# A change to a kernel

A Trainium2 kernel in Tile for eight cores. Each change is traced through the code before it is run; then its result is given, and at the end why.

## The inputs

From the reference program:

~~~python
kernel_name = 'mk_seq_preln_d1_jaxref_r8_d16aee'
_drawn_inputs = setup_float32
def setup_float32(seed: int=0):
    np.random.seed(seed)
    _w = jnp.asarray
    def _L0_attn_setup():
        import jax, jax.numpy as jnp
        import numpy as np
        LN_EPS = 1e-05
        def _phi(x):
            return jax.nn.elu(x) + 1.0
        key = jax.random.key(0)
        ks = jax.random.split(key, 5)
        B, N, D = (4, 1024, 128)
        s = 1.0 / np.sqrt(D)
        return {'H': jax.random.normal(ks[0], (B, N, D), dtype=jnp.float32), 'W_qkv': jax.random.normal(ks[1], (3 * D, D), dtype=jnp.float32) * s, 'b_qkv': jax.random.normal(ks[2], (3 * D,), dtype=jnp.float32) * 0.01, 'W_proj': jax.random.normal(ks[3], (D, D), dtype=jnp.float32) * s, 'b_proj': jax.random.normal(ks[4], (D,), dtype=jnp.float32) * 0.01, 'gamma': jnp.ones((D,), dtype=jnp.float32), 'beta': jnp.zeros((D,), dtype=jnp.float32)}
    _L0_attn_in = _L0_attn_setup()
    def _L0_ffn_setup():
        import jax, jax.numpy as jnp
        import numpy as np
        D_MODEL = 128
        HIDDEN = 512
        N_EXPERTS = 8
        TOP_K = 2
        key = jax.random.key(0)
        k_x, k_r, k_w1, k_w2 = jax.random.split(key, 4)
        x = jax.random.normal(k_x, (2, 128, D_MODEL), dtype=jnp.float32)
        Wr = jax.random.normal(k_r, (D_MODEL, N_EXPERTS), dtype=jnp.float32) * 0.02
        W1 = jax.random.normal(k_w1, (N_EXPERTS, D_MODEL, HIDDEN), dtype=jnp.float32) * 0.02
        W2 = jax.random.normal(k_w2, (N_EXPERTS, HIDDEN, D_MODEL), dtype=jnp.float32) * 0.02
        return {'x': x, 'Wr': Wr, 'W1': W1, 'W2': W2}
    _L0_ffn_in = _L0_ffn_setup()
    _d = {'L0_attn_H': _L0_attn_in['H'], 'L0_attn_W_qkv': _L0_attn_in['W_qkv'], 'L0_attn_b_qkv': _L0_attn_in['b_qkv'], 'L0_attn_W_proj': _L0_attn_in['W_proj'], 'L0_attn_b_proj': _L0_attn_in['b_proj'], 'L0_attn_gamma': _L0_attn_in['gamma'], 'L0_attn_beta': _L0_attn_in['beta'], 'L0_ffn_Wr': _L0_ffn_in['Wr'], 'L0_ffn_W1': _L0_ffn_in['W1'], 'L0_ffn_W2': _L0_ffn_in['W2']}
    _x0 = _d['L0_attn_H']
    _d['L0_attn_H'] = jax.random.normal(jax.random.fold_in(jax.random.key(0), 1), (16, 256, 128), dtype=_x0.dtype)
    del _x0
    return _d
def setup_float32(seed=0):
    import zlib
    import numpy as np
    out = dict(_drawn_inputs(seed))
    spreads = {'L0_attn_gamma': (1.0, 0.2), 'L0_attn_beta': (0.0, 0.1)}
    factors = {'L0_ffn_Wr': 4.756, 'L0_ffn_W1': 4.547, 'L0_ffn_W2': 4.492}
    for name, (base, spread) in spreads.items():
        noise = np.random.default_rng([zlib.crc32(name.encode()), seed]).standard_normal(out[name].shape)
        drawn = base * np.exp(spread * noise) if base else spread * noise
        out[name] = jnp.asarray(drawn.astype(out[name].dtype))
    for name, factor in factors.items():
        out[name] = (out[name] * factor).astype(out[name].dtype)
    return out
def setup_inputs():
    return {k: jnp.asarray(v).astype(jnp.bfloat16) for k, v in setup_float32(0).items()}
~~~

## The kernel

This version passes the check below.

~~~python
import numpy as np
import ml_dtypes
import concourse.tile as tile
import concourse.bass as bass
from concourse import mybir
from concourse.libnrt import PhysicalAddress, get_dma_mask_from_physical, logical_to_physical_core_id
BF = mybir.dt.bfloat16
F32 = mybir.dt.float32
F16 = mybir.dt.float16
I32 = mybir.dt.int32
ALU = mybir.AluOpType
ACT = mybir.ActivationFunctionType
AX = mybir.AxisListType
ET = mybir.EngineType
GROUP = [list(range(8))]
NS = 960
BIG = 12582912.0
def input_shard_spec():
    return {"L0_attn_H": (("core_a", "core_b", "hbm"), None, None)}
def _consts():
    p = np.arange(128)
    ident = np.eye(128)
    cen = ident - 1.0 / 128
    ltri = p[:, None] < p[None, :]
    h_row = p // 8
    h_col = (p // 8 % 4) * 4 + p // 32
    m = h_row[:, None] == h_col[None]
    e = np.arange(8)
    ehx = np.tile(np.concatenate([np.tile(e / 2.0, 4), -0.25 * np.ones(8)])[None], (128, 1))
    cb = np.concatenate([ident, cen, m, ltri, ehx], 1).astype(ml_dtypes.bfloat16)
    sel = np.zeros((128, 128))
    sel[p, p // 64 * 64 + p % 2 * 32 + p % 64 // 2] = 1
    sel = sel.astype(ml_dtypes.bfloat16)
    mha = (p // 8 % 4)[:, None] == np.arange(4)[None]
    slot = p[:, None] + 128 * np.arange(8)[None]
    k = np.arange(7)
    row = np.concatenate([
        64 + 64 * e,
        [0], np.full(8, -BIG - 1),
        (k[:, None] + 6 - e[None]).ravel(),
    ])
    cf = np.concatenate([mha, slot, np.tile(row[None], (128, 1))], 1).astype(np.float32)
    return cb, sel, cf
def kernel(tc, ins, outs):
    nc = tc.nc
    H, Wqkv, bqkv = ins["L0_attn_H"], ins["L0_attn_W_qkv"], ins["L0_attn_b_qkv"]
    Wp, bp = ins["L0_attn_W_proj"], ins["L0_attn_b_proj"]
    gamma, beta = ins["L0_attn_gamma"], ins["L0_attn_beta"]
    Wr, W1, W2 = ins["L0_ffn_Wr"], ins["L0_ffn_W1"], ins["L0_ffn_W2"]
    out = outs[0]
    V, S, G, PE = nc.vector, nc.scalar, nc.gpsimd, nc.tensor
    cb_np, sel_np, cf_np = _consts()
    cbd = nc.inline_tensor(cb_np, name="cbd")
    seld = nc.inline_tensor(sel_np, name="seld")
    cfd = nc.inline_tensor(cf_np, name="cfd")
    with (
        tc.sbuf_pool(name="sb", bufs=1) as sb,
        tc.manual_schedule(engines={ET.PE, ET.SP, ET.Activation, ET.DVE, ET.Pool}),
    ):
        def T(shape, dt, name):
            return sb.tile(shape, dt, name=name)
        S.preload_act_table_set("natural_log_exp_and_others")
        h_sb = T([128, 4, 128], BF, "h_sb")
        for b in range(2):
            nc.sync.dma_start(out=h_sb[b * 64:(b + 1) * 64], in_=H[b].rearrange("(t r) d -> r t d", t=4))
        cb = T([128, 552], BF, "cb")
        nc.sync.dma_start(out=cb[:], in_=cbd[:, :])
        wq_sb = T([128, 3, 128], BF, "wq_sb")
        nc.sync.dma_start(out=wq_sb[:], in_=Wqkv[:, :].rearrange("(s p) c -> p s c", p=128))
        wp_sb = T([128, 128], BF, "wp_sb")
        nc.sync.dma_start(out=wp_sb[:], in_=Wp[:, :])
        wr_sb = T([128, 8], BF, "wr_sb")
        nc.sync.dma_start(out=wr_sb[:], in_=Wr[:, :])
        ga_c = T([128, 1], BF, "ga_c")
        nc.sync.dma_start(out=ga_c[:], in_=gamma[:, None])
        cf = T([128, 85], F32, "cf")
        nc.sync.dma_start(out=cf[:], in_=cfd[:, :])
        be_b = T([128, 128], BF, "be_b")
        nc.sync.dma_start(out=be_b[:], in_=beta[None, :].to_broadcast([128, 128]))
        bp_c = T([128, 1], BF, "bp_c")
        nc.sync.dma_start(out=bp_c[:], in_=bp[:, None])
        be_c = T([128, 1], BF, "be_c")
        nc.sync.dma_start(out=be_c[:], in_=beta[:, None])
        ga_b = T([128, 128], BF, "ga_b")
        nc.sync.dma_start(out=ga_b[:], in_=gamma[None, :].to_broadcast([128, 128]))
        wall = T([128, 2, 8, 512], BF, "wall")
        wo = T([128, 7, 2, 512], BF, "wo")
        sel = T([128, 2, 2, 32], BF, "sel")
        for e, f in ((0, 4), (4, 8)):
            nc.sync.dma_start(out=wall[:, 0, e:f], in_=W1[e:f].rearrange("e p c -> p e c"))
        nc.sync.dma_start(out=sel[:], in_=seld[:, :].rearrange("p (a b c) -> p a b c", a=2, b=2))
        for e, f in ((0, 4), (4, 8)):
            nc.sync.dma_start(out=wall[:, 1, e:f].rearrange("p e (c d) -> p (e c) d", c=4), in_=W2[e:f].rearrange("e (c p) d -> p (e c) d", p=128))
        bqz = T([128, 384], BF, "bqz")
        V.memset(bqz[:], 0.0)
        zw = T([128, 512], BF, "zw")
        V.memset(zw[:], 0.0)
        V.memset(bqz[0:2, 0:256], 1.0)
        onesq = T([128, 128], BF, "onesq")
        V.memset(onesq[:], 1.0)
        ones16 = T([128, 128], F16, "ones16")
        V.memset(ones16[:], 1.0)
        vx = T([128, 4, 132], BF, "vx")
        V.memset(vx[:, :, 128:132], 1.0)
        lg = T([128, 4, 9], F32, "lg")
        V.memset(lg[:], -3e38)
        rst = T([128, 4, 9], F32, "rst")
        V.memset(rst[:], 0.0)
        V.memset(rst[:, :, 0:1], -3e38)
        eps = T([128, 1], F32, "eps")
        V.memset(eps[:], 1e-5)
        mone = T([128, 1], F32, "mone")
        V.memset(mone[:], -1.0)
        mo = T([128, 9], F32, "mo")
        V.memset(mo[:], 7.0)
        xg = T([128, 1024], BF, "xg")
        ysl = T([128, 8, 128], BF, "ysl")
        V.memset(ysl[64:128, 7], 0.0)
        every = [T([128, 8, 256], BF, f"every{a}") for a in range(2)]
        G.dma_start(out=bqz[0:1, 256:384].rearrange("o (hb ha v) -> o hb ha v", hb=4, ha=4),
                    in_=bqkv[256:384].rearrange("(ha hb v) -> hb ha v", hb=4, ha=4)[None])
        G.dma_start(out=bqz[0:1, 0:256], in_=bqkv[None, 0:256])
        ioi = T([128, NS], I32, "ioi")
        G.iota(ioi[:], pattern=[[1, NS]], base=0, channel_multiplier=0)
        iof = T([128, NS], F16, "iof")
        G.tensor_copy(iof[:], ioi[:])
        ident, cen, mask, ltri, ehx = cb[:, 0:128], cb[:, 128:256], cb[:, 256:384], cb[:, 384:512], cb[:, 512:552]
        mha, slot = cf[:, 0:4], cf[:, 4:12]
        thr8, soff, k56 = cf[:, 12:20], cf[:, 20:29], cf[:, 29:85].rearrange("p (k e) -> p k e", k=7)
        pid = nc.partition_id(engines=[ET.SP, ET.Activation, ET.Pool])
        with tc.psum_pool(name="ps", bufs=1) as ps:
            def warm(n, tag, cols=256):
                wm = ps.tile([128, 512], F32, name=f"wm{nc.next_id()}", tag=tag)
                for _ in range(n):
                    PE.matmul(wm[:, 0:cols], lhsT=zw[:, 0:128], rhs=zw[:, 0:cols], start=True, stop=True)
            warm(13, "b1")
            HT_ps = ps.tile([128, 512], BF, name="HT_ps", tag="b2")
            for t in range(4):
                PE.transpose(HT_ps[:, t * 128:(t + 1) * 128], h_sb[:, t], ident)
            k_ps = [ps.tile([128, 2, 128], F32, name=f"k_ps{i}", tag=f"b{6 + i}") for i in range(2)]
            for i in range(2):
                PE.matmul(k_ps[i][:], lhsT=onesq[:], rhs=bqz[:, 128:256].unsqueeze(1).to_broadcast([128, 2, 128]), start=True, stop=False)
            wT_ps = ps.tile([128, 384], BF, name="wT_ps", tag="b1")
            for s in range(3):
                PE.transpose(wT_ps[:, s * 128:(s + 1) * 128], wq_sb[:, s], ident)
            wpz = T([128, 4, 128], BF, "wpz")
            wpv = wp_sb[:].rearrange("e (it ig i2 v) -> e it i2 ig v", it=2, ig=4, i2=2)
            def expand(eng, k):
                o, i = wpz[:, k].rearrange("p (a b c) -> p a b c", a=4, b=4), wpv[:, k // 2, k % 2].unsqueeze(2).to_broadcast([128, 4, 4, 8])
                eng.tensor_copy(o, i)
            st1 = T([128, 4, 6], F32, "st1")
            mv1 = T([128, 4, 2], F32, "mv1")
            r1 = T([128, 4], F32, "r1")
            xn = T([128, 4, 128], BF, "xn")
            for i in range(2):
                sl = slice(2 * i, 2 * i + 2)
                for t in (2 * i, 2 * i + 1):
                    V.bn_stats(st1[:, t], h_sb[:, t])
                for t in (2 * i, 2 * i + 1):
                    V.bn_aggr(mv1[:, t], st1[:, t])
                S.activation(r1[:, sl], mv1[:, sl, 1], ACT.Ln, bias=1e-5)
                S.activation(r1[:, sl], r1[:, sl], ACT.Exp, scale=-0.5)
            for k in range(4):
                expand(G, k)
            HT = T([128, 512], BF, "HT")
            for t in range(4):
                V.tensor_scalar(xn[:, t], h_sb[:, t], mv1[:, t, 0:1], r1[:, t:t + 1], op0=ALU.subtract, op1=ALU.mult)
            wT = T([128, 384], BF, "wT")
            S.copy(wT[:, 0:256], wT_ps[:, 0:256])
            S.copy(
                wT[:, 256:384].rearrange("p (hb ha v) -> p ha hb v", hb=4, ha=4),
                wT_ps[:, 256:384].rearrange("p (ha hb v) -> p ha hb v", hb=4, ha=4),
            )
            wc_ps = ps.tile([128, 8], F32, name="wc_ps", tag="b4")
            PE.matmul(wc_ps[:], lhsT=cen, rhs=wr_sb[:], start=True, stop=True)
            wrc = T([128, 8], F32, "wrc")
            S.copy(wrc[:], wc_ps[:])
            wz1_ps = ps.tile([128, 4, 128], F32, name="wz1_ps", tag="b0")
            wzb = T([128, 4, 128], BF, "wzb")
            gaf = T([128, 1], F32, "gaf")
            G.tensor_copy(gaf[:], ga_c[:])
            gm9 = T([128, 9], F32, "gm9")
            G.tensor_scalar(gm9[:, 8:9], gaf[:], 1.0 / 128, None, op0=ALU.mult)
            G.tensor_scalar(gm9[:, 0:8], wrc[:], gaf[:], None, op0=ALU.mult)
            gmb = T([128, 9], BF, "gmb")
            G.tensor_copy(gmb[:], gm9[:])
            gml = T([128, 9], BF, "gml")
            G.tensor_tensor(gml[:], gm9[:], gmb[:], op=ALU.subtract)
            wrh = T([128, 8], BF, "wrh")
            G.tensor_copy(wrh[:], wrc[:])
            wrl = T([128, 8], BF, "wrl")
            G.tensor_tensor(wrl[:], wrc[:], wrh[:], op=ALU.subtract)
            q1 = T([128, 4], F32, "q1")
            G.tensor_scalar(q1[:], r1[:], 1.0, None, op0=ALU.add)
            xT_ps = [ps.tile([128, 256], BF, name=f"xT_ps{i}", tag=f"b{5 - i}") for i in range(2)]
            xT = T([128, 512], BF, "xT")
            for t in range(2):
                PE.transpose(xT_ps[0][:, t * 128:(t + 1) * 128], xn[:, t], ident)
            for k in range(4):
                PE.matmul(wz1_ps[:, k], lhsT=wpz[:, k], rhs=cen, start=True, stop=True)
            for t in range(2):
                PE.transpose(xT_ps[1][:, t * 128:(t + 1) * 128], xn[:, 2 + t], ident)
            S.copy(xT[:, 0:256], xT_ps[0][:])
            V.tensor_copy(xT[:, 256:512], xT_ps[1][:])
            S.copy(wzb[:], wz1_ps[:])
            ek = T([128, 4, 128], BF, "ek")
            kk = T([128, 4, 128], BF, "kk")
            for t in range(4):
                PE.matmul(k_ps[t // 2][:, t % 2], lhsT=xT[:, t * 128:(t + 1) * 128], rhs=wT[:, 128:256], start=False, stop=t % 2 == 1)
            xv = xT[:].rearrange("p (t b r i) -> p b i t r", t=4, b=2, r=4)
            q_ps = [ps.tile([128, 256], F32, name=f"q_ps{b}", tag=f"b{1 - b}") for b in range(2)]
            for b in range(2):
                PE.matmul(q_ps[b][:], lhsT=bqz[:, 0:128], rhs=onesq[:].unsqueeze(1).to_broadcast([128, 2, 128]), start=True, stop=False)
                PE.matmul(q_ps[b][:], lhsT=wT[:, 0:128], rhs=xv[:, b], start=False, stop=True)
            R_ps = ps.tile([128, 9], F32, name="R_ps", tag="b4")
            PE.matmul(R_ps[:], lhsT=cen, rhs=gmb[:], start=True, stop=False)
            PE.matmul(R_ps[:], lhsT=cen, rhs=gml[:], start=False, stop=True)
            Rf = T([128, 9], F32, "Rf")
            Rb = T([128, 9], BF, "Rb")
            Rl = T([128, 9], BF, "Rl")
            v_ps = ps.tile([128, 4, 128], F32, name="v_ps", tag="b3")
            PE.matmul(v_ps[:], lhsT=onesq[:], rhs=bqz[:, 256:384].unsqueeze(1).to_broadcast([128, 4, 128]), start=True, stop=False)
            for t in range(4):
                PE.matmul(v_ps[:, t], lhsT=xT[:, t * 128:(t + 1) * 128], rhs=wT[:, 256:384], start=False, stop=t == 3)
            bsum = T([128, 1], F32, "bsum")
            V.tensor_reduce(bsum[:], be_b[:], axis=AX.X, op=ALU.add)
            wz1 = T([128, 4, 4, 128], BF, "wz1")
            wz3 = T([128, 4, 2, 4, 9], BF, "wz3")
            def masked(dst, src, ha):
                V.tensor_scalar(dst[:, ha], src, mha[:, ha:ha + 1], None, op0=ALU.mult)
            masked(wz1, wzb[:], 2)
            eqq = T([128, 512], BF, "eqq")
            qT = T([128, 512], BF, "qT")
            for i in range(2):
                sl = slice(2 * i, 2 * i + 2)
                S.activation(ek[:, sl], k_ps[i][:], ACT.Exp, bias=-1.0)
                V.scalar_tensor_tensor(kk[:, sl], k_ps[i][:], 1.0, ek[:, sl], op0=ALU.max, op1=ALU.min)
            for b in range(2):
                sl = slice(b * 256, b * 256 + 256)
                S.activation(eqq[:, sl], q_ps[b][:], ACT.Exp, bias=-1.0)
            S.copy(vx[:, :, 0:128], v_ps[:])
            S.copy(Rf[:], R_ps[:])
            S.copy(Rb[:], R_ps[:])
            g_ps = [ps.tile([128, 132], F32, name=f"g_ps{b}", tag=f"b{5 - b}") for b in range(2)]
            k1_ps = [ps.tile([128, 1], F32, name=f"k1_ps{b}", tag=f"b{6 + b}") for b in range(2)]
            for t in range(4):
                for b in range(2):
                    PE.matmul(k1_ps[b][:], lhsT=kk[b * 64:(b + 1) * 64, t], rhs=vx[b * 64:(b + 1) * 64, t, 128:129], start=t == 0, stop=t == 3)
            mhab = T([128, 4], BF, "mhab")
            G.tensor_copy(mhab[:], mha)
            G.tensor_tensor(wz1[:, 0], wzb[:], mhab[:, 0:1].unsqueeze(2).to_broadcast([128, 4, 128]), op=ALU.mult)
            kden = T([128, 2, 128], BF, "kden")
            kvbd = T([128, 2, 128], BF, "kvbd")
            for b in range(2):
                sl = slice(b * 256, b * 256 + 256)
                V.scalar_tensor_tensor(qT[:, sl], q_ps[b][:], 1.0, eqq[:, sl], op0=ALU.max, op1=ALU.min)
                V.tensor_scalar(kden[:, b], mask, k1_ps[b][:], None, op0=ALU.mult)
            D_ps = [ps.tile([128, 4, 4, 16], F32, name=f"D_ps{b}", tag=("b6", "b1")[b]) for b in range(2)]
            U_ps = [ps.tile([128, 4, 4, 16], F32, name=f"U_ps{b}", tag=("b7", "b3")[b]) for b in range(2)]
            rinv = T([128, 2, 2, 128], F32, "rinv")
            oT = T([128, 4, 2, 64], BF, "oT")
            qv = qT[:].rearrange("p (b it ig i2 j) -> p b ig it i2 j", b=2, it=2, ig=4, i2=2)
            def heads(dst, w_, b):
                for hb in range(4):
                    for ig in range(4):
                        PE.matmul(dst[b][ig * 32:ig * 32 + 32, :, hb, :].rearrange("p (a c) j -> p a c j", a=2), lhsT=w_[:, b, hb * 32:hb * 32 + 32],
                                  rhs=qv[:, b, ig], start=True, stop=True)
            def flat(x, its):
                return x[:, its.start * 2:its.stop * 2].rearrange("p k hb j -> p k (hb j)")
            both = slice(0, 2)
            heads(D_ps, kden, 0)
            for t in range(4):
                for b in range(2):
                    PE.matmul(g_ps[b][:, 0:128], lhsT=kk[b * 64:(b + 1) * 64, t], rhs=vx[b * 64:(b + 1) * 64, t, 0:128], start=t == 0, stop=t == 3)
            heads(D_ps, kden, 1)
            G.tensor_tensor(Rl[:], Rf[:], Rb[:], op=ALU.subtract)
            def rv(b, its):
                return rinv[:, b, its].rearrange("p i (k c) -> p (i k) c", k=2)
            S.activation(rv(0, both), flat(D_ps[0], both), ACT.Ln)
            S.activation(rv(0, both), rv(0, both), ACT.Exp, scale=-1.0)
            S.activation(rv(1, both), flat(D_ps[1], both), ACT.Ln)
            for it in range(2):
                S.activation(rv(1, slice(it, it + 1)), rv(1, slice(it, it + 1)), ACT.Exp, scale=-1.0)
            for b in range(2):
                V.tensor_tensor(kvbd[:, b], g_ps[b][:, 0:128], mask, op=ALU.mult)
            wz3_ps = ps.tile([128, 4, 9], F32, name="wz3_ps", tag="b6")
            for k in range(4):
                PE.matmul(wz3_ps[:, k], lhsT=wpz[:, k], rhs=Rb[:], start=True, stop=False)
                PE.matmul(wz3_ps[:, k], lhsT=wpz[:, k], rhs=Rl[:], start=False, stop=True)
            heads(U_ps, kvbd, 0)
            P1 = [(ps.tile([128, len(ts), 128], F32, name=f"P1{ts[0]}", tag=tag), ts) for tag, ts in (("b0", [0]), ("b5", [1]), ("b4", [2, 3]))]
            P3 = ps.tile([128, 4, 9], F32, name="P3", tag="b1")
            bpl = bp_c[:].to_broadcast([128, 128])
            d, ts = P1[0]
            PE.matmul(d[:], lhsT=bpl, rhs=cen.unsqueeze(1).to_broadcast([128, len(ts), 128]), start=True, stop=False)
            heads(U_ps, kvbd, 1)
            for d, ts in P1[1:]:
                PE.matmul(d[:], lhsT=bpl, rhs=cen.unsqueeze(1).to_broadcast([128, len(ts), 128]), start=True, stop=False)
            for n, r in enumerate((Rb[:], Rl[:])):
                PE.matmul(P3[:], lhsT=bpl, rhs=r.unsqueeze(1).to_broadcast([128, 4, 9]), start=n == 0, stop=False)
            lgb = T([128, 4, 8], F32, "lgb")
            wz3b = T([128, 2, 36], BF, "wz3b")
            V.tensor_copy(wz3b[:, 0], wz3_ps[:].rearrange("p k c -> p (k c)"))
            masked(wz1, wzb[:], 3)
            V.tensor_tensor(wz3b[:, 1], wz3_ps[:].rearrange("p k c -> p (k c)"), wz3b[:, 0], op=ALU.subtract)
            for b, its in ((0, both), (1, slice(0, 1)), (1, slice(1, 2))):
                V.scalar_tensor_tensor(oT[:, its.start * 2:its.stop * 2, b], rv(b, its), 1e6, flat(U_ps[b], its), op0=ALU.min, op1=ALU.mult)
            masked(wz1, wzb[:], 1)
            for a in range(4):
                S.activation(wz3[:, a].rearrange("p l k c -> p (l k c)"), wz3b[:].rearrange("p l c -> p (l c)"), ACT.Copy, scale=mha[:, a:a + 1])
            S.copy(HT[:], HT_ps[:])
            for i, ks in ((2, (0, 1)), (0, (0, 1)), (2, (2, 3)), (0, (2, 3)), (1, (0, 1, 2, 3))):
                d, ts = P1[i]
                for k in ks:
                    PE.matmul(d[:], lhsT=oT[:, k].rearrange("p b c -> p (b c)"), rhs=wz1[:, ts[0]:ts[-1] + 1, k], start=False, stop=k == 3)
            lb_ps = ps.tile([128, 5, 8], F32, name="lb_ps", tag="b2")
            for t in range(4):
                for n, r in enumerate((wrh, wrl)):
                    PE.matmul(lb_ps[:, t], lhsT=HT[:, t * 128:(t + 1) * 128], rhs=r[:], start=n == 0, stop=n == 1)
            for n, r in enumerate((wrh, wrl)):
                PE.matmul(lb_ps[:, 4], lhsT=be_c[:].to_broadcast([128, 128]), rhs=r[:], start=n == 0, stop=n == 1)
            base = T([128, 4, 128], F32, "base")
            G.tensor_tensor(base[:], h_sb[:], q1[:].unsqueeze(2).to_broadcast([128, 4, 128]), op=ALU.mult)
            mr = T([128, 4], F32, "mr")
            G.tensor_tensor(mr[:], mv1[:, :, 0], r1[:], op=ALU.mult)
            G.tensor_tensor(base[:], base[:], mr[:].unsqueeze(2).to_broadcast([128, 4, 128]), op=ALU.subtract)
            G.tensor_tensor(base[:], base[:], be_b[:].unsqueeze(1).to_broadcast([128, 4, 128]), op=ALU.add)
            bmean = T([128, 1], F32, "bmean")
            G.tensor_scalar(bmean[:], bsum[:], 1.0 / 128, None, op0=ALU.mult)
            mub = T([128, 4], F32, "mub")
            G.tensor_scalar(mub[:], mv1[:, :, 0], bmean[:], None, op0=ALU.add)
            st2 = T([128, 2, 6], F32, "st2")
            mv2 = T([128, 4, 2], F32, "mv2")
            junk = T([128, 4, 129], BF, "junk")
            r2 = T([128, 4], F32, "r2")
            g1 = T([128, 4, 128], F32, "g1")
            for t in range(2):
                V.bn_stats(st2[:, t], P1[2][0][:, t])
            for t in range(2):
                V.bn_aggr(mv2[:, 2 + t], st2[:, t])
            V.tensor_tensor(lgb[:], lb_ps[:, 0:4], q1[:].unsqueeze(2).to_broadcast([128, 4, 8]), op=ALU.mult)
            warm(2, "b6")
            for hl in range(2):
                for k in range(4):
                    PE.matmul(P3[:], lhsT=oT[:, k].rearrange("p b c -> p (b c)"), rhs=wz3[:, :, hl, k], start=False, stop=hl == 1 and k == 3)
            for t in range(2):
                S.activation(junk[:, t, 0:128], P1[t][0][:, 0], ACT.Square, scale=128 ** -0.5, accum_out=mv2[:, t, 1:2])
            S.activation(r2[:], mv2[:, :, 1], ACT.Ln, bias=1e-5)
            S.activation(r2[:], r2[:], ACT.Exp, scale=-0.5)
            def gammas(i):
                d, ts = P1[i]
                V.tensor_tensor(g1[:, ts[0]:ts[-1] + 1], d[:], ga_b[:].unsqueeze(1).to_broadcast([128, len(ts), 128]), op=ALU.mult)
            gammas(2)
            V.tensor_tensor(lgb[:], lgb[:], lb_ps[:, 4].unsqueeze(1).to_broadcast([128, 4, 8]), op=ALU.add)
            gammas(0)
            lgv = lg[:, :, 1:9]
            V.tensor_tensor(lgv, P3[:, :, 0:8], r2[:].unsqueeze(2).to_broadcast([128, 4, 8]), op=ALU.mult)
            mu = T([128, 4], F32, "mu")
            V.tensor_tensor(mu[:], P3[:, :, 8], r2[:], op=ALU.mult)
            V.tensor_tensor(lgv, lgv, lgb[:], op=ALU.add)
            gammas(1)
            seen = T([128, 4, 9], F32, "seen")
            V.tensor_tensor_scan(seen[:].rearrange("p a b -> p (a b)"), rst[:].rearrange("p a b -> p (a b)"), lg[:].rearrange("p a b -> p (a b)"), 0.0, op0=ALU.add, op1=ALU.max)
            xs = T([128, 4, 128], F32, "xs")
            V.scalar_tensor_tensor(xs[:, 3], g1[:, 3], r2[:, 3:4], base[:, 3], op0=ALU.mult, op1=ALU.add)
            m1 = seen[:, :, 8]
            eq = T([128, 4, 9], F32, "eq")
            V.tensor_tensor(eq[:], seen[:], m1.unsqueeze(2).to_broadcast([128, 4, 9]), op=ALU.is_equal)
            oh = T([128, 4, 8], BF, "oh")
            V.tensor_tensor(oh[:], eq[:, :, 1:9], eq[:, :, 0:8], op=ALU.subtract)
            t1 = T([128, 128], F32, "t1")
            xm = T([128, 4, 128], F32, "xm")
            xc = T([128, 4, 128], BF, "xc")
            ss3 = T([128, 4], F32, "ss3")
            r3 = T([128, 4], F32, "r3")
            me = T([128, 4], F32, "me")
            S.activation(t1[:], g1[:, 2], ACT.Copy, scale=r2[:, 2:3])
            G.tensor_tensor(xs[:, 2], t1[:], base[:, 2], op=ALU.add)
            for t in (0, 1):
                V.scalar_tensor_tensor(xs[:, t], g1[:, t], r2[:, t:t + 1], base[:, t], op0=ALU.mult, op1=ALU.add)
            G.tensor_tensor(mu[:], mu[:], mub[:], op=ALU.add)
            G.tensor_tensor(me[:], mu[:], mu[:], op=ALU.mult)
            X = T([128, 2, 2, 128], F32, "X")
            xd = tc.dram_tile([2, 4, 64, 128], F32, name="xd")
            for b in range(2):
                nc.sync.dma_start(out=xd[b].rearrange("t r d -> r t d"), in_=xs[b * 64:b * 64 + 64])
            G.tensor_tensor(xm[:, 2:4], xs[:, 2:4], mu[:, 2:4].unsqueeze(2).to_broadcast([128, 2, 128]), op=ALU.subtract)
            for t in (3, 2, 0, 1):
                S.activation(junk[:, t, 0:128], xs[:, t], ACT.Square, scale=128 ** -0.5, accum_out=ss3[:, t:t + 1])
            G.tensor_tensor(ss3[:], ss3[:], me[:], op=ALU.subtract)
            G.tensor_tensor(xm[:, 0:2], xs[:, 0:2], mu[:, 0:2].unsqueeze(2).to_broadcast([128, 2, 128]), op=ALU.subtract)
            S.activation(r3[:], ss3[:], ACT.Ln, bias=1e-5)
            S.activation(r3[:], r3[:], ACT.Exp, scale=-0.5)
            for t in (2, 3):
                S.activation(xc[:, t], xm[:, t], ACT.Copy, scale=r3[:, t:t + 1])
        with tc.psum_pool(name="fps", bufs=1, reuse_waits="tile") as fp:
            def warm(n, tag, cols=256):
                wm = fp.tile([128, 512], F32, name=f"wm{nc.next_id()}", tag=tag)
                for _ in range(n):
                    PE.matmul(wm[:, 0:cols], lhsT=zw[:, 0:128], rhs=zw[:, 0:cols], start=True, stop=True)
            warm(8, "rk")
            rk = fp.tile([128, 5, 8], F32, name="rk", tag="rk")
            PE.matmul(rk[:].rearrange("p a b -> p (a b)"), lhsT=onesq[:], rhs=ehx, start=True, stop=False)
            for u in range(4):
                PE.matmul(rk[:, u + 1:5], lhsT=onesq[:], rhs=oh[:, u].unsqueeze(1).to_broadcast([128, 4 - u, 8]), start=False, stop=False)
            PE.matmul(rk[:, 0:4], lhsT=ltri, rhs=oh[:], start=False, stop=True)
            warm(8, "pr")
            V.tensor_scalar(mo[:, 1:9], rk[:, 4], 0.9985 / 64, BIG, op0=ALU.mult, op1=ALU.add)
            ge = T([128, 4, 8], F32, "ge")
            V.tensor_tensor(ge[:], rk[:, 0:4], thr8.unsqueeze(1).to_broadcast([128, 4, 8]), op=ALU.is_ge)
            cum = T([128, 9], F32, "cum")
            V.tensor_tensor_scan(cum[:], soff, mo[:], 0.0, op0=ALU.add, op1=ALU.add)
            V.tensor_tensor(ge[:], ge[:], oh[:], op=ALU.mult)
            ro = T([128, 4, 16], F32, "ro")
            V.tensor_tensor(ro[:, :, 0:8], rk[:, 0:4], oh[:], op=ALU.mult)
            V.scalar_tensor_tensor(ro[:, :, 8:16], cum[:, 0:8].unsqueeze(1).to_broadcast([128, 4, 8]), 64.0, ge[:], op0=ALU.mult, op1=ALU.mult)
            le = T([128, 7, 8], F32, "le")
            V.tensor_tensor(le[:], cum[:, 1:9].unsqueeze(1).to_broadcast([128, 7, 8]), k56, op=ALU.is_le)
            pos = T([128, 4], F32, "pos")
            V.tensor_reduce(pos[:], ro[:], axis=AX.X, op=ALU.add)
            pos16 = T([128, 4], F16, "pos16")
            G.tensor_copy(pos16[:], pos[:])
            posd = tc.dram_tile([4, 128], F16, name="posd")
            nc.sync.dma_start(out=posd[:].rearrange("t p -> p t"), in_=pos16[:])
            G.tensor_tensor(xc[:, 0:2], xm[:, 0:2], r3[:, 0:2].unsqueeze(2).to_broadcast([128, 2, 128]), op=ALU.mult)
            S.preload_act_table_set("gelu_and_others")
            P_ = [T([128, NS], BF, f"P{t}") for t in range(4)]
            part = (slice(0, 256), slice(256, 512), slice(512, 768), slice(768, NS))
            xg_ps = [fp.tile([128, p_.stop - p_.start], F32, name=f"xg_ps{i}", tag=("x0", "x1", "y0", "pr")[i]) for i, p_ in enumerate(part)]
            def w(layer, tl, c):
                return wall[:, layer, tl, c * 128:c * 128 + 128] if tl < 8 else wo[:, tl - 8, layer, c * 128:c * 128 + 128]
            h_ps, hT = {}, {}
            def layer1(pr):
                n = 2 if pr < 7 else 1
                h_ps[pr] = fp.tile([128, 4, 128], F32, name=f"h_ps{pr}", tag={2: "sp", 5: "x0", 6: "rk", 7: "sp"}.get(pr, "h"), bufs=1 if pr in (2, 5, 6, 7) else 2)
                hT[pr] = T([128, 4, 128], BF, f"hT{pr}")
                for q in range(n):
                    for c in range(4):
                        PE.matmul(h_ps[pr][:, c, q * 64:q * 64 + 64], lhsT=w(0, 2 * pr + q, c), rhs=xg[:, pr * 128 + q * 64:pr * 128 + q * 64 + 64], start=True, stop=True)
                S.activation(hT[pr][:, :, 0:64 * n], h_ps[pr][:, :, 0:64 * n], ACT.Gelu)
            def layer2(pr0):
                ys = [fp.tile([128, 2 if pr0 < 6 else 1, 128], F32, name=f"y_ps{pr0}{i}", tag="h" if i else ("x1", "y0", "pr", "x1")[pr0 // 2], bufs=1 + i) for i in range(1 if pr0 < 6 else 2)]
                for i, pr in enumerate((pr0, pr0 + 1)):
                    n = 2 if pr < 7 else 1
                    y = ys[0][:, i] if pr0 < 6 else ys[i][:, 0]
                    for c in range(4):
                        for q in range(n):
                            PE.matmul(y[q * 64:q * 64 + 64], lhsT=hT[pr][:, c, q * 64:q * 64 + 64], rhs=w(1, 2 * pr + q, c), start=c == 0, stop=c == 3)
                if pr0 < 4:
                    V.tensor_copy(ysl[:, pr0:pr0 + 2], ys[0][:])
                elif pr0 < 6:
                    S.copy(ysl[:, pr0:pr0 + 2], ys[0][:])
                else:
                    S.copy(ysl[:, 6], ys[0][:, 0])
                    S.copy(ysl[0:64, 7], ys[1][0:64, 0])
            def scatter(i, ts=(2, 3, 0, 1)):
                sp = part[i] if i < 2 else slice(512, NS)
                for t in ts:
                    V.tensor_scalar(P_[t][:, sp], iof[:, sp], pos[:, t:t + 1], None, op0=ALU.is_equal)
            def gather(i, ts):
                for t in ts:
                    PE.matmul(xg_ps[i][:], lhsT=xc[:, t], rhs=P_[t][:, part[i]], start=t == 2, stop=t == 1)
            def slots(eng, i, lo, hi):
                (eng.copy if eng is S else eng.tensor_copy)(xg[:, lo:hi], xg_ps[i][:, lo - part[i].start:hi - part[i].start])
            PT = [T([128, 512], BF, f"PT{s}") for s in range(8)]
            def perm(eng, pr, bs=slice(0, 2)):
                eng.tensor_scalar(PT[pr][:].rearrange("q (b t r) -> q b t r", b=2, t=4)[:, bs], prow[:].rearrange("q (t b r) -> q b t r", t=4, b=2)[:, bs], slot[:, pr:pr + 1], None, op0=ALU.is_equal)
            def unsort(prs, a, ss=(0, 1)):
                for s in ss:
                    for pr in prs:
                        PE.matmul(out_ps[2 * a + s][:], lhsT=PT[pr][:, a * 256 + s:a * 256 + 256:2], rhs=ysl[:, pr], start=pr == 0, stop=pr == 7)
            scatter(0, (2, 3))
            eoff = T([128, 7], F32, "eoff")
            V.tensor_reduce(eoff[:], le[:], axis=AX.X, op=ALU.add)
            scatter(0, (0,))
            eoi = T([128, 7], I32, "eoi")
            V.tensor_scalar(eoi[:], eoff[:], 7.0, None, op0=ALU.min)
            scatter(0, (1,))
            prow = T([128, 512], F16, "prow")
            for k in (0, 2, 1, 3):
                if k == 2:
                    reg = nc.sync.value_load(eoi[0:1, k:k + 1], min_val=0, max_val=7)
                    nc.sync.dma_start(out=wo[:, k].unsqueeze(2), in_=wall[:, :, bass.ds(reg, 1)])
                    nc.sync.dma_start(out=prow[:], in_=posd[:].rearrange("t p -> (t p)")[None, :].to_broadcast([128, 512]))
                else:
                    reg = G.value_load(eoi[0:1, k:k + 1], min_val=0, max_val=7)
                    G.tensor_copy(wo[:, k].unsqueeze(2), wall[:, :, bass.ds(reg, 1)])
            nc.sync.dma_start(out=X[:].rearrange("p b s d -> p b (s d)"), in_=xd[:].rearrange("b t (x s) d -> (t x) b (s d)", s=2))
            scatter(1, (2, 3, 0))
            gather(0, (2, 3, 0, 1))
            slots(V, 0, 0, 128)
            slots(V, 0, 128, 256)
            scatter(1, (1,))
            gather(1, (2, 3, 0))
            layer1(0)
            gather(1, (1,))
            slots(S, 1, 256, 512)
            layer1(1)
            scatter(2)
            _, regs = nc.values_load_multi_w_load_instructions(eoi[0:1, 4:7], engines=[ET.DVE], min_val=0, max_val=7)
            def own(k):
                V.tensor_copy(wo[:, k].unsqueeze(2), wall[:, :, bass.ds(regs[k - 4], 1)])
            for t in (2, 3, 0):
                gather(2, (t,))
                gather(3, (t,))
            gather(2, (1,))
            layer1(2)
            slots(V, 2, 512, 640)
            slots(V, 2, 640, 768)
            gather(3, (1,))
            slots(S, 3, 768, 960)
            layer1(3)
            lg2 = T([128, 4, 8], F32, "lg2")
            m2 = T([128, 4], F32, "m2")
            z = T([128, 4], F32, "z")
            zb = T([128, 4], BF, "zb")
            zp = T([128, 4], F32, "zp")
            zs = T([128, 4, 4, 32], BF, "zs")
            own(4)
            own(5)
            layer1(4)
            layer1(5)
            own(6)
            layer1(6)
            layer1(7)
            V.scalar_tensor_tensor(lg2[:], oh[:], -1e30, lgv, op0=ALU.mult, op1=ALU.add)
            perm(V, 0)
            V.tensor_reduce(m2[:], lg2[:], axis=AX.X, op=ALU.max)
            perm(V, 1)
            V.tensor_tensor(z[:], m1, m2[:], op=ALU.subtract)
            perm(V, 2)
            V.tensor_tensor(z[:], z[:], r3[:], op=ALU.mult)
            S.activation(z[:], z[:], ACT.Tanh, scale=0.5)
            perm(G, 7)
            G.tensor_scalar(zb[:], z[:], 0.5, 0.5, op0=ALU.mult, op1=ALU.add)
            G.tensor_tensor(zs[:], sel[:].rearrange("p a b x -> p (a b) x").unsqueeze(2).to_broadcast([128, 4, 4, 32]), zb[:].unsqueeze(1).unsqueeze(3).to_broadcast([128, 4, 4, 32]), op=ALU.mult)
            layer2(0)
            perm(V, 3, slice(0, 1))
            perm(V, 4, slice(0, 1))
            layer2(2)
            perm(V, 5, slice(0, 1))
            perm(V, 6, slice(0, 1))
            layer2(4)
            for pr in range(3, 7):
                perm(V, pr, slice(1, 2))
            layer2(6)
            out_ps = [fp.tile([128, 128], F32, name=f"out_ps{t}", tag=g) for t, g in enumerate(("rk", "x0", "sp", "y0"))]
            zp_ps = fp.tile([128, 4], F32, name="zp_ps", tag="pr")
            unsort(range(6), 0)
            for k in range(4):
                PE.matmul(zp_ps[:, k:k + 1], lhsT=zs[:, k].rearrange("p t x -> p (t x)"), rhs=onesq[:, 0:1], start=True, stop=True)
            S.copy(zp[:], zp_ps[:])
            unsort((6,), 0)
            unsort((7,), 0)
            unsort(range(8), 1)
            res = [T([128, 2, 128], BF, f"res{a}") for a in range(2)]
            for k in range(4):
                V.scalar_tensor_tensor(res[k // 2][:, k % 2], out_ps[k][:], zp[:, k:k + 1], X[:, k // 2, k % 2], op0=ALU.mult, op1=ALU.add)
            pieces = [(0, (0, 2)), (0, (2, 4)), (0, (4, 6)), (0, (6, 8)), (1, (0, 4)), (1, (4, 6)), (1, (6, 8))]
            with tc.collective(replica_groups=GROUP, shared_outs=[e[:] for e in every], sems=len(pieces)) as cc:
                for arm in tc.SwitchCoreId([ET.Pool], n=256):
                    rank = arm.logical % 8
                    me = arm.pa.phys
                    route = []
                    for r in range(8):
                        src = logical_to_physical_core_id(arm.logical - rank + r, arm.node_id_4, trn_type="TRN2")
                        dst = logical_to_physical_core_id(arm.logical - rank, arm.node_id_4, trn_type="TRN2")
                        route.append((src, dst, get_dma_mask_from_physical(src, dst)))
                    src, dst, mask = route[rank]
                    assert src == me, (src, me)
                    to = PhysicalAddress.from_phys(dst, node_id=arm.node_id_4)
                    for k, (b, who) in enumerate(pieces):
                        n = 256 if rank else 16
                        if rank in range(*who):
                            cc.remote_dma(every[b][:, rank, 0:n], res[b][:].rearrange("p s d -> p (s d)")[:, 0:n], remote_sem=cc.sems[k],
                                          pid=to.pnc, routing_id=to.rid, dma_engine_mask=mask)
                    if rank == 0:
                        for k, (b, who) in enumerate(pieces):
                            cc.wait_inc(cc.sems[k], sum(bin(route[r][2]).count("1") for r in range(*who)), acquire=[every[b][:, max(who[0], 1):who[1]]])
            ov = out.rearrange("(r b) (y s) d -> b y r (s d)", r=8, b=2, s=2)
            with tc.If(pid == 0):
                for b, eng in ((0, nc.scalar), (1, nc.gpsimd)):
                    eng.dma_start(out=ov[b, :, 0], in_=res[b][:].rearrange("p s d -> p (s d)"))
                for b, who in pieces:
                    r = slice(max(who[0], 1), who[1])
                    nc.sync.dma_start(out=ov[b, :, r], in_=every[b][:, r])
~~~

## The check

Each version is built for the chip and then run in the instruction-level simulator with its race detector on. The run must end, and the outputs must be finite and agree with the reference within bounds. A version can fail by a data race, a semaphore race, a deadlock, NaN or inf, wrong values, a read of memory that it has not written, or a refusal by the build. The simulator fills memory that was never written with NaN and refuses most reads of bytes that still belong to an earlier tile. Tile gives a tile its slot at its first write; tiles of one tag take their slots in the order in which the code first writes them, while other ready work may be reordered; a deadlock over slots is found when the kernel is built. The race detector takes semaphore waits and drains, with what follows from them, as order. Queue order serves between TensorE's matmuls and transposes, except in the row-tile case below; on another engine it does not order a compute instruction's write after an earlier compute instruction's read, whatever the distance. It also counts as data races, when nothing orders them, two engines on one PSUM bank and 32-partition quadrant, reads included; two matmuls from different row tiles of one tiling mode into one bank and quadrant; and two Pool instructions in which different Q7 cores both read or both write the same 16 partitions, the cores being counted from each operand's start partition. A wait on an engine's compute instruction covers its earlier compute instructions. Most reads of SBUF or PSUM bytes last written under another tensor's name are refused, padding included.

## Change 1, to the kernel above

~~~diff
--- before.py
+++ after.py
@@ -109,6 +109,8 @@
         V.memset(rst[:, :, 0:1], -3e38)
         eps = T([128, 1], F32, "eps")
         V.memset(eps[:], 1e-5)
+        mhalf = T([128, 4], F32, "mhalf")
+        V.memset(mhalf[:], -0.5)
         mone = T([128, 1], F32, "mone")
         V.memset(mone[:], -1.0)
         mo = T([128, 9], F32, "mo")
@@ -313,6 +315,9 @@
                 d, ts = P1[i]
                 for k in ks:
                     PE.matmul(d[:], lhsT=oT[:, k].rearrange("p b c -> p (b c)"), rhs=wz1[:, ts[0]:ts[-1] + 1, k], start=False, stop=k == 3)
+            for hl in range(2):
+                for k in range(4):
+                    PE.matmul(P3[:], lhsT=oT[:, k].rearrange("p b c -> p (b c)"), rhs=wz3[:, :, hl, k], start=False, stop=hl == 1 and k == 3)
             lb_ps = ps.tile([128, 5, 8], F32, name="lb_ps", tag="b2")
             for t in range(4):
                 for n, r in enumerate((wrh, wrl)):
@@ -325,10 +330,6 @@
             G.tensor_tensor(mr[:], mv1[:, :, 0], r1[:], op=ALU.mult)
             G.tensor_tensor(base[:], base[:], mr[:].unsqueeze(2).to_broadcast([128, 4, 128]), op=ALU.subtract)
             G.tensor_tensor(base[:], base[:], be_b[:].unsqueeze(1).to_broadcast([128, 4, 128]), op=ALU.add)
-            bmean = T([128, 1], F32, "bmean")
-            G.tensor_scalar(bmean[:], bsum[:], 1.0 / 128, None, op0=ALU.mult)
-            mub = T([128, 4], F32, "mub")
-            G.tensor_scalar(mub[:], mv1[:, :, 0], bmean[:], None, op0=ALU.add)
             st2 = T([128, 2, 6], F32, "st2")
             mv2 = T([128, 4, 2], F32, "mv2")
             junk = T([128, 4, 129], BF, "junk")
@@ -338,61 +339,53 @@
                 V.bn_stats(st2[:, t], P1[2][0][:, t])
             for t in range(2):
                 V.bn_aggr(mv2[:, 2 + t], st2[:, t])
-            V.tensor_tensor(lgb[:], lb_ps[:, 0:4], q1[:].unsqueeze(2).to_broadcast([128, 4, 8]), op=ALU.mult)
             warm(2, "b6")
-            for hl in range(2):
-                for k in range(4):
-                    PE.matmul(P3[:], lhsT=oT[:, k].rearrange("p b c -> p (b c)"), rhs=wz3[:, :, hl, k], start=False, stop=hl == 1 and k == 3)
             for t in range(2):
                 S.activation(junk[:, t, 0:128], P1[t][0][:, 0], ACT.Square, scale=128 ** -0.5, accum_out=mv2[:, t, 1:2])
-            S.activation(r2[:], mv2[:, :, 1], ACT.Ln, bias=1e-5)
-            S.activation(r2[:], r2[:], ACT.Exp, scale=-0.5)
+            S.preload_act_table_set("gelu_and_others")
+            G.tensor_scalar(r2[:], mv2[:, :, 1], 1e-5, None, op0=ALU.add)
+            G.tensor_tensor(r2[:], r2[:], mhalf[:], op=ALU.pow)
             def gammas(i):
                 d, ts = P1[i]
                 V.tensor_tensor(g1[:, ts[0]:ts[-1] + 1], d[:], ga_b[:].unsqueeze(1).to_broadcast([128, len(ts), 128]), op=ALU.mult)
             gammas(2)
-            V.tensor_tensor(lgb[:], lgb[:], lb_ps[:, 4].unsqueeze(1).to_broadcast([128, 4, 8]), op=ALU.add)
-            gammas(0)
+            V.tensor_tensor(lgb[:], lb_ps[:, 0:4], q1[:].unsqueeze(2).to_broadcast([128, 4, 8]), op=ALU.mult)
             lgv = lg[:, :, 1:9]
             V.tensor_tensor(lgv, P3[:, :, 0:8], r2[:].unsqueeze(2).to_broadcast([128, 4, 8]), op=ALU.mult)
+            V.tensor_tensor(lgb[:], lgb[:], lb_ps[:, 4].unsqueeze(1).to_broadcast([128, 4, 8]), op=ALU.add)
             mu = T([128, 4], F32, "mu")
             V.tensor_tensor(mu[:], P3[:, :, 8], r2[:], op=ALU.mult)
             V.tensor_tensor(lgv, lgv, lgb[:], op=ALU.add)
-            gammas(1)
             seen = T([128, 4, 9], F32, "seen")
             V.tensor_tensor_scan(seen[:].rearrange("p a b -> p (a b)"), rst[:].rearrange("p a b -> p (a b)"), lg[:].rearrange("p a b -> p (a b)"), 0.0, op0=ALU.add, op1=ALU.max)
             xs = T([128, 4, 128], F32, "xs")
-            V.scalar_tensor_tensor(xs[:, 3], g1[:, 3], r2[:, 3:4], base[:, 3], op0=ALU.mult, op1=ALU.add)
             m1 = seen[:, :, 8]
             eq = T([128, 4, 9], F32, "eq")
             V.tensor_tensor(eq[:], seen[:], m1.unsqueeze(2).to_broadcast([128, 4, 9]), op=ALU.is_equal)
             oh = T([128, 4, 8], BF, "oh")
             V.tensor_tensor(oh[:], eq[:, :, 1:9], eq[:, :, 0:8], op=ALU.subtract)
-            t1 = T([128, 128], F32, "t1")
+            t1 = T([128, 2, 128], F32, "t1")
             xm = T([128, 4, 128], F32, "xm")
             xc = T([128, 4, 128], BF, "xc")
             ss3 = T([128, 4], F32, "ss3")
             r3 = T([128, 4], F32, "r3")
             me = T([128, 4], F32, "me")
-            S.activation(t1[:], g1[:, 2], ACT.Copy, scale=r2[:, 2:3])
-            G.tensor_tensor(xs[:, 2], t1[:], base[:, 2], op=ALU.add)
-            for t in (0, 1):
-                V.scalar_tensor_tensor(xs[:, t], g1[:, t], r2[:, t:t + 1], base[:, t], op0=ALU.mult, op1=ALU.add)
+            G.tensor_tensor(t1[:, 0], g1[:, 2], r2[:, 2:3].to_broadcast([128, 128]), op=ALU.mult)
+            S.activation(t1[:, 1], g1[:, 3], ACT.Copy, scale=r2[:, 3:4])
+            G.tensor_tensor(xs[:, 2], t1[:, 0], base[:, 2], op=ALU.add)
+            G.tensor_tensor(xs[:, 3], t1[:, 1], base[:, 3], op=ALU.add)
+            bmean = T([128, 1], F32, "bmean")
+            G.tensor_scalar(bmean[:], bsum[:], 1.0 / 128, None, op0=ALU.mult)
+            mub = T([128, 4], F32, "mub")
+            G.tensor_scalar(mub[:], mv1[:, :, 0], bmean[:], None, op0=ALU.add)
             G.tensor_tensor(mu[:], mu[:], mub[:], op=ALU.add)
             G.tensor_tensor(me[:], mu[:], mu[:], op=ALU.mult)
+            G.tensor_scalar(me[:], me[:], -1e-5, None, op0=ALU.add)
+            gammas(0)
+            gammas(1)
+            def residual(t):
+                V.scalar_tensor_tensor(xs[:, t], g1[:, t], r2[:, t:t + 1], base[:, t], op0=ALU.mult, op1=ALU.add)
             X = T([128, 2, 2, 128], F32, "X")
-            xd = tc.dram_tile([2, 4, 64, 128], F32, name="xd")
-            for b in range(2):
-                nc.sync.dma_start(out=xd[b].rearrange("t r d -> r t d"), in_=xs[b * 64:b * 64 + 64])
-            G.tensor_tensor(xm[:, 2:4], xs[:, 2:4], mu[:, 2:4].unsqueeze(2).to_broadcast([128, 2, 128]), op=ALU.subtract)
-            for t in (3, 2, 0, 1):
-                S.activation(junk[:, t, 0:128], xs[:, t], ACT.Square, scale=128 ** -0.5, accum_out=ss3[:, t:t + 1])
-            G.tensor_tensor(ss3[:], ss3[:], me[:], op=ALU.subtract)
-            G.tensor_tensor(xm[:, 0:2], xs[:, 0:2], mu[:, 0:2].unsqueeze(2).to_broadcast([128, 2, 128]), op=ALU.subtract)
-            S.activation(r3[:], ss3[:], ACT.Ln, bias=1e-5)
-            S.activation(r3[:], r3[:], ACT.Exp, scale=-0.5)
-            for t in (2, 3):
-                S.activation(xc[:, t], xm[:, t], ACT.Copy, scale=r3[:, t:t + 1])
         with tc.psum_pool(name="fps", bufs=1, reuse_waits="tile") as fp:
             def warm(n, tag, cols=256):
                 wm = fp.tile([128, 512], F32, name=f"wm{nc.next_id()}", tag=tag)
@@ -408,9 +401,11 @@
             V.tensor_scalar(mo[:, 1:9], rk[:, 4], 0.9985 / 64, BIG, op0=ALU.mult, op1=ALU.add)
             ge = T([128, 4, 8], F32, "ge")
             V.tensor_tensor(ge[:], rk[:, 0:4], thr8.unsqueeze(1).to_broadcast([128, 4, 8]), op=ALU.is_ge)
+            residual(0)
             cum = T([128, 9], F32, "cum")
             V.tensor_tensor_scan(cum[:], soff, mo[:], 0.0, op0=ALU.add, op1=ALU.add)
             V.tensor_tensor(ge[:], ge[:], oh[:], op=ALU.mult)
+            residual(1)
             ro = T([128, 4, 16], F32, "ro")
             V.tensor_tensor(ro[:, :, 0:8], rk[:, 0:4], oh[:], op=ALU.mult)
             V.scalar_tensor_tensor(ro[:, :, 8:16], cum[:, 0:8].unsqueeze(1).to_broadcast([128, 4, 8]), 64.0, ge[:], op0=ALU.mult, op1=ALU.mult)
@@ -418,12 +413,23 @@
             V.tensor_tensor(le[:], cum[:, 1:9].unsqueeze(1).to_broadcast([128, 7, 8]), k56, op=ALU.is_le)
             pos = T([128, 4], F32, "pos")
             V.tensor_reduce(pos[:], ro[:], axis=AX.X, op=ALU.add)
+            xd = tc.dram_tile([2, 4, 64, 128], F32, name="xd")
+            for b in range(2):
+                nc.sync.dma_start(out=xd[b].rearrange("t r d -> r t d"), in_=xs[b * 64:b * 64 + 64])
+            G.tensor_tensor(xm[:, 2:4], xs[:, 2:4], mu[:, 2:4].unsqueeze(2).to_broadcast([128, 2, 128]), op=ALU.subtract)
+            for t in (2, 3, 0, 1):
+                S.activation(junk[:, t, 0:128], xs[:, t], ACT.Square, scale=128 ** -0.5, accum_out=ss3[:, t:t + 1])
+            G.tensor_tensor(ss3[:], ss3[:], me[:], op=ALU.subtract)
+            G.tensor_tensor(r3[:], ss3[:], mhalf[:], op=ALU.pow)
+            G.tensor_tensor(xm[:, 0:2], xs[:, 0:2], mu[:, 0:2].unsqueeze(2).to_broadcast([128, 2, 128]), op=ALU.subtract)
+            for t in (2, 3):
+                S.activation(xc[:, t], xm[:, t], ACT.Copy, scale=r3[:, t:t + 1])
             pos16 = T([128, 4], F16, "pos16")
-            G.tensor_copy(pos16[:], pos[:])
+            V.tensor_copy(pos16[:], pos[:])
             posd = tc.dram_tile([4, 128], F16, name="posd")
             nc.sync.dma_start(out=posd[:].rearrange("t p -> p t"), in_=pos16[:])
-            G.tensor_tensor(xc[:, 0:2], xm[:, 0:2], r3[:, 0:2].unsqueeze(2).to_broadcast([128, 2, 128]), op=ALU.mult)
-            S.preload_act_table_set("gelu_and_others")
+            for t in (0, 1):
+                S.activation(xc[:, t], xm[:, t], ACT.Copy, scale=r3[:, t:t + 1])
             P_ = [T([128, NS], BF, f"P{t}") for t in range(4)]
             part = (slice(0, 256), slice(256, 512), slice(512, 768), slice(768, NS))
             xg_ps = [fp.tile([128, p_.stop - p_.start], F32, name=f"xg_ps{i}", tag=("x0", "x1", "y0", "pr")[i]) for i, p_ in enumerate(part)]
@@ -474,7 +480,7 @@
             V.tensor_reduce(eoff[:], le[:], axis=AX.X, op=ALU.add)
             scatter(0, (0,))
             eoi = T([128, 7], I32, "eoi")
-            V.tensor_scalar(eoi[:], eoff[:], 7.0, None, op0=ALU.min)
+            G.tensor_scalar(eoi[:], eoff[:], 7.0, None, op0=ALU.min)
             scatter(0, (1,))
             prow = T([128, 512], F16, "prow")
             for k in (0, 2, 1, 3):
@@ -488,8 +494,8 @@
             nc.sync.dma_start(out=X[:].rearrange("p b s d -> p b (s d)"), in_=xd[:].rearrange("b t (x s) d -> (t x) b (s d)", s=2))
             scatter(1, (2, 3, 0))
             gather(0, (2, 3, 0, 1))
-            slots(V, 0, 0, 128)
-            slots(V, 0, 128, 256)
+            slots(S, 0, 0, 128)
+            slots(S, 0, 128, 256)
             scatter(1, (1,))
             gather(1, (2, 3, 0))
             layer1(0)
~~~

### Trace

1. The diff in order.
 - `mhalf` [128,4] F32 is added, filled with -0.5 by VectorE.
 - The P3 matmul loop moves ahead of `lb_ps`, in PSUM tag b1.
 - `bmean`/`mub` move later on Pool.
 - `r2` changes from Ln/Exp on ScalarE to add and pow on Pool; the gelu table preload moves up.
 - The lgb/lgv order changes, and gammas(0) and gammas(1) move behind the one-hot.
 - `t1` grows to [128,2,128]; the product for xs[:,2] and the sum for xs[:,3] go to Pool, while xs 0 and 1 become `residual(t)`, called in the second PSUM scope.
 - `me` gains -1e-5, and `r3` becomes a Pool pow.
 - The xd stores, xm, Squares and xc move after `pos`; `pos16` goes to VectorE, xc[:,0:2] to ScalarE, `eoi` to Pool, and the `slots(…, 0, …)` copies to ScalarE.

2. Is `mhalf` ready and large enough? `V.memset(mhalf[:], -0.5)` fills all 128x4 words early. Both readers use `mhalf[:]` against [128,4] operands, `r2` and `ss3`. Growth is 16 bytes before padding plus 512 bytes for `t1`. The visible large tiles (wall 16384, wo 14336, every 8192, P 7680, PT 8192, hT 8192 bytes per partition) stay far below 208 KiB.

3. Does the earlier P3 loop read operands in time? It reads `oT[:, k]` and `wz3[:, :, hl, k]`. The `for a in range(4)` activations write all of wz3 before it in the text. The three scalar_tensor_tensor trips write oT: batch 0 both halves, batch 1 k 0-1, then k 2-3. The group opened at `start=n == 0` with n=0; trips hl=0,k=0 to hl=1,k=3 all have start=False, and the last has stop. Nothing else opens a group in b1 between them, so no bits are cleared.

4. Can that move make a cycle? TensorE now waits for wz3 before lb_ps. ScalarE makes wz3 from wz3b, which VectorE makes from wz3_ps, completed earlier on TensorE. lb_ps takes tag b2 after `S.copy(HT[:], HT_ps[:])`, which ScalarE issues after wz3. Neither chain needs lb_ps. `warm(2, "b6")` follows wz3_ps, whose readers are the two wz3b instructions. No cycle.

5. Is `r2` legal and complete on Pool? `G.tensor_scalar(r2[:], mv2[:, :, 1], 1e-5, None, op0=ALU.add)` reads SBUF only. Column 1 of tiles 2 and 3 comes from bn_aggr, and of tiles 0 and 1 from the Square accumulators. Column 0 of tiles 0 and 1 is never written, but the stride skips it. Variance plus 1e-5 is positive, so power -0.5 is finite. The two Pool instructions cover the same partitions from start 0, hence core k meets only its own 16 partitions. The Trainium skill does not say whether Pool takes pow in a tensor-tensor form; that remains a residual risk.

6. Does the table preload leave a function without its table? After it the printed ScalarE functions are Square was just before it, then Copy, Square, Gelu and Tanh; no Ln or Exp remains, since r2 and r3 left that engine. The Trainium skill's ScalarE activation LUT page says a missing function yields garbage silently, but that a compiler pass inserts a load before any activation that needs one. A Square outside the set would thus cost a load. Tanh already ran after this preload.

7. Logit order: lgb = lb*q1; lgv = P3*r2; lgb += lb row 4; lgv += lgb. The same sum results. `lb_ps` is read by VectorE after TensorE's five groups. `mu` = P3 column 8 times r2 is unchanged.

8. Is any PSUM bank touched by two engines? gammas(0) and gammas(1) read b0 and b5, which ScalarE squared earlier. VectorE has by then consumed r2, which depends on mv2 and so on both Squares, so ScalarE's reads are finished. gammas(2) reads P1[2] in b4, a tile that only VectorE reads.

9. Does the second PSUM scope write banks too soon? `warm(8, "rk")` takes a bank whose last readers may be gammas(0) or gammas(1). Tile makes the new tile wait for the former tile's accessors. VectorE issues both gammas without needing anything from the new scope, so that wait ends. `oh`, needed by rk, precedes them on VectorE.

10. The xs parts. Index 2: `t1[:, 0]` is g1[:,2]*r2, then plus base. Index 3: ScalarE writes `t1[:, 1]` from g1[:,3], then Pool adds base. gammas(2) covers ts [2,3], so both are written. `residual(0)` and `residual(1)` stand before `pos`, and the xd stores and Squares stand after. All four rows of xs are thus written before a DMA reads `xs[b * 64:b * 64 + 64]`. g1 and t1 lie in SBUF, so Pool is allowed to read them.

11. Third normalisation: me = mu*mu - 1e-5, so ss3 - me = mean square - mu² + 1e-5, the former variance plus bias. The base of the pow is positive save for rounding far below 1e-5. `mub` is now computed directly before `mu + mub`; `bsum` and `mv1` come from VectorE long before. Squares run for t = 2,3,0,1, filling all four ss3 columns before Pool subtracts.

12. xc: the Copy activations for 2 and 3 need xm[:,2:4] and r3; those for 0 and 1 need xm[:,0:2], which Pool issues after r3. The ScalarE sequence is Squares, four Copies, then slots; Pool needs only the Squares. No circle forms.

13. `pos16` on VectorE directly after `pos` is a same-engine read after write. The VectorE page says the DRAIN after every DVE op does not make that safe, and Tile issues semaphore waits for tracked tiles. Values are converted to F16 as before. SP runs xd stores, posd store, then value_load of eoi; none of their producers depends on SP beyond its loads at the start.

14. `eoi` on Pool: min against 7.0, F32 into I32, integral values. Pool loads k=0 itself, SP loads k=2, VectorE loads 4 to 6, all after it in the text. eoff comes from VectorE's reduce before scatter(0,(0,)). Pool reaches this after its xm work, which needs only ScalarE and VectorE.

15. Do the ScalarE slots block? First trip: gather(0) ends, ScalarE copies 0:128 and 128:256, then layer1(0) reads xg[:,0:128] and its Gelu follows. TensorE does gather(1,(2,3,0)), layer1(0), gather(1,(1,)), and then `slots(S, 1, 256, 512)` follows Gelu 0. layer1(0) needs only the first copies. Later x0 is taken by h_ps[5] after ScalarE's reads. The chain moves forward.

16. Weighing: every moved read keeps its writer ahead, no bank gains an unordered pair, and the arithmetic stays equivalent. The riskiest new access is Pool's read of mv2 from two engines, closed by the Squares and bn_aggr that fill column 1 ahead of it. What stays open is the legality of pow on Pool. The forecast is a pass.

Verdict before the run: it passes the check (chance of passing: 82 in 100).

### Result

The version passed the check.

## Why change 1 passed

A near version deadlocked:

~~~text
concourse.bass_interp.DeadlockException: Deadlock detected!
Core 0, ins I-533, BassTilePoolBoundary (release boundary of pool ps) from kernel.py::133 deadlocked waiting for instruction I-570, InstTensorTensor from kernel.py::350 to complete in instruction I-533
Core 0, ins I-533, BassTilePoolBoundary (release boundary of pool ps) from kernel.py::133 deadlocked waiting for instruction I-1796, BassTileRelease from test.py::541 to start in instruction I-533
Core 0, ins I-534, BassTilePoolBoundary (alloc boundary of pool fps) from kernel.py::388 deadlocked waiting for instruction I-533, BassTilePoolBoundary (release boundary of pool ps) from kernel.py::133 to start in instruction I-534
[cut]
~~~

From that version to this one:

~~~diff
--- before.py
+++ after.py
@@ -383,4 +383,5 @@
             G.tensor_scalar(me[:], me[:], -1e-5, None, op0=ALU.add)
             gammas(0)
+            gammas(1)
             def residual(t):
                 V.scalar_tensor_tensor(xs[:, t], g1[:, t], r2[:, t:t + 1], base[:, t], op0=ALU.mult, op1=ALU.add)
@@ -404,5 +405,4 @@
             cum = T([128, 9], F32, "cum")
             V.tensor_tensor_scan(cum[:], soff, mo[:], 0.0, op0=ALU.add, op1=ALU.add)
-            gammas(1)
             V.tensor_tensor(ge[:], ge[:], oh[:], op=ALU.mult)
             residual(1)
~~~

`gammas(1)` multiplies `P1[1]`, a tile of pool `ps`, into `g1`. The break shown above concerns its place relative to the second PSUM scope, since this change already moves `gammas(0)`, `gammas(1)` and the residuals later. Here both calls stand after the `me` add and before `with tc.psum_pool(name="fps"`, so VectorE's last reads of `ps` need nothing from `fps`.

The near version called `gammas(1)` after the `cum` scan, behind `V.tensor_scalar(mo[:, 1:9], rk[:, 4], …)`. VectorE is under `tc.manual_schedule`, so that order stands. `rk` is a tile of `fps`. The message says that the `fps` alloc boundary I-534 waits for the `ps` release boundary I-533, which waits for I-570, a tensor_tensor from line 350. Counted from the hunk headers, line 350 is the multiplication inside `gammas`, and of its three calls only `gammas(1)`, the call that moved, stands behind the `fps` boundary of line 388. I-570 was queued behind the reads of `rk`, whose matmuls need `fps`: a cycle.

The rule comes from the message and the code: the boundary of the next pool on the old pool's bytes waits for the release of the old pool, so no read of the old pool may be queued behind work that needs the new one. `residual(0)` and `residual(1)` may stay in the second scope because `g1`, `r2`, `base` and `xs` are SBUF tiles.

The trace in hindsight. The forecast was right. Step 9 decided it: it asks whether the second scope can start and closes on "VectorE issues both gammas without needing anything from the new scope", which is exactly what the near version broke. Its wait was described tile by tile and the old readers of the `rk` bank were a guess ("may be"); the message shows a boundary for the whole of `ps`. The pass settles step 5's doubt about pow on Pool for the builder and simulator, not for the chip; it does not show whether Square costs the extra table load of step 6. Step 14 names only `k=0` for Pool, but the loop also gives Pool `k=1` and `k=3`; the order it argues holds for them too.

To carry over. When reads of a PSUM tile are moved later, check that on their engine's fixed queue they still come before the first instruction that needs a tile of the next PSUM pool on the old pool's bytes, because that pool's boundary waits for the old one's release.
